# Rescheduling of the four engine streams, unchanged-tile stores moved to the scalar queue, and one fewer dense tile per image

A Trainium2 kernel in raw Bass, reviewed for correctness before it was run.

## The reference

~~~python
import numpy as np
import jax
import jax.numpy as jnp
def _softmax(x, axis=-1):
    return jax.nn.softmax(x, axis=axis)
def _gelu(x):
    return jax.nn.gelu(x, approximate=True)
def _silu(x):
    return jax.nn.silu(x)
def _sigmoid(x):
    return jax.nn.sigmoid(x)
def _layernorm(x, axis=-1, eps=1e-5):
    m = jnp.mean(x, axis=axis, keepdims=True)
    v = jnp.var(x, axis=axis, keepdims=True)
    return (x - m) / jnp.sqrt(v + eps)
def _scatter_add(tgt, idx, src, axis=0):
    return tgt.at[idx].add(src)
def _segment_sum(src, seg, n):
    return jax.ops.segment_sum(src, seg, n)
kernel_name = 'mk_conv_preact_d1_conv_nchw256_e681e6'
def setup_inputs(seed: int = 0):
    np.random.seed(seed)
    _w = jnp.asarray
    def _rec_inputs():
        import jax
        import jax.numpy as jnp
        _gk = jax.random.key(seed)
        x = 1.508e-05 + 1 * jax.random.normal(jax.random.fold_in(_gk, 1), (4, 256, 256, 256), jnp.float32)
        return x
    x = _rec_inputs()
    def _L0_conv_setup():
        import jax, jax.numpy as jnp
        import numpy as np
        N = 4
        C = 256
        H = 256
        W = 256
        P = 32
        W_GRAD = 0.5
        W_ACT = 0.5
        PROP = 0.5
        def _grad_mag(x):
            n, c, h, w = x.shape
            xf = x.reshape(n * c, 1, h, w)
            gx = jnp.array([[[[-1.0, 0.0, 1.0]]]], dtype=x.dtype)
            gy = jnp.array([[[[-1.0], [0.0], [1.0]]]], dtype=x.dtype)
            dn = ('NCHW', 'OIHW', 'NCHW')
            ex = jax.lax.conv_general_dilated(xf, gx, (1, 1), ((0, 0), (1, 1)), dimension_numbers=dn)
            ey = jax.lax.conv_general_dilated(xf, gy, (1, 1), ((1, 1), (0, 0)), dimension_numbers=dn)
            return (jnp.abs(ex) + jnp.abs(ey)).reshape(n, c, h, w)
        key = jax.random.key(seed)
        x = jax.random.normal(key, (N, C, H, W), dtype=jnp.float32)
        return {'x': x}
    _L0_conv_all = _L0_conv_setup()
    _L0_conv_in = {k: v for k, v in _L0_conv_all.items() if k in ()}
    del _L0_conv_all
    return {
        "x": x,
    }
def reference(x):
    import jax
    import jax.numpy as jnp
    def _L0_conv_ref(x):
        import jax, jax.numpy as jnp
        import numpy as np
        N = 4
        C = 256
        H = 256
        W = 256
        P = 32
        W_GRAD = 0.5
        W_ACT = 0.5
        PROP = 0.5
        def _grad_mag(x):
            n, c, h, w = x.shape
            xf = x.reshape(n * c, 1, h, w)
            gx = jnp.array([[[[-1.0, 0.0, 1.0]]]], dtype=x.dtype)
            gy = jnp.array([[[[-1.0], [0.0], [1.0]]]], dtype=x.dtype)
            dn = ('NCHW', 'OIHW', 'NCHW')
            ex = jax.lax.conv_general_dilated(xf, gx, (1, 1), ((0, 0), (1, 1)), dimension_numbers=dn)
            ey = jax.lax.conv_general_dilated(xf, gy, (1, 1), ((1, 1), (0, 0)), dimension_numbers=dn)
            return (jnp.abs(ex) + jnp.abs(ey)).reshape(n, c, h, w)
        n = x.shape[0]
        nh, nw = (H // P, W // P)
        num_patches = nh * nw
        k = max(1, int(PROP * C))
        s = W_GRAD * _grad_mag(x) + W_ACT * jnp.abs(x)
        sp = s.reshape(n, C, nh, P, nw, P).mean(axis=(3, 5))
        sp = sp.reshape(n, C, num_patches)
        order = jnp.argsort(-sp, axis=1)
        ranks = jnp.argsort(order, axis=1)
        mask = (ranks < k).astype(x.dtype)
        mask_sp = mask.reshape(n, C, nh, nw)[:, :, :, None, :, None]
        out = (x.reshape(n, C, nh, P, nw, P) * mask_sp).reshape(n, C, H, W)
        return out
    def _gn(v, G=32, eps=1e-5):
        B_, C_, H_, W_ = v.shape
        g = v.reshape(B_, G, C_ // G, H_, W_)
        m = jnp.mean(g, axis=(2, 3, 4), keepdims=True)
        s = jnp.var(g, axis=(2, 3, 4), keepdims=True)
        return ((g - m) / jnp.sqrt(s + eps)).reshape(v.shape)
    def _ln_c(v, eps=1e-6):
        m = jnp.mean(v, axis=1, keepdims=True)
        s = jnp.var(v, axis=1, keepdims=True)
        return (v - m) / jnp.sqrt(s + eps)
    def _ln_t(v, eps=1e-5):
        m = jnp.mean(v, axis=-1, keepdims=True)
        s = jnp.var(v, axis=-1, keepdims=True)
        return (v - m) / jnp.sqrt(s + eps)
    def _to_tokens(v):
        B_, C_, H_, W_ = v.shape
        return v.reshape(B_, C_, H_ * W_).transpose(0, 2, 1)
    def _from_tokens(t, like):
        B_, C_, H_, W_ = like.shape
        return t.transpose(0, 2, 1).reshape(B_, C_, H_, W_)
    x = x + _L0_conv_ref(_gn(x))
    return x
_drawn_inputs = setup_inputs
def setup_inputs(seed=0):
    import zlib
    import numpy as np
    out = dict(_drawn_inputs(seed))
    spreads = {}
    factors = {}
    for name, (base, spread) in spreads.items():
        noise = np.random.default_rng([zlib.crc32(name.encode()), seed]).standard_normal(out[name].shape)
        drawn = base * np.exp(spread * noise) if base else spread * noise
        out[name] = jnp.asarray(drawn.astype(out[name].dtype))
    for name, factor in factors.items():
        out[name] = (out[name] * factor).astype(out[name].dtype)
    return out
~~~

## The kernel before

This version passed the check below.

~~~python
import concourse.bass as bass
from concourse import mybir
from contextlib import ExitStack
FP32 = mybir.dt.float32
BF16 = mybir.dt.bfloat16
INT32 = mybir.dt.int32
UINT32 = mybir.dt.uint32
ALU = mybir.AluOpType
ACT = mybir.ActivationFunctionType
AX = mybir.AxisListType
IMAGES, CHANNELS, HEIGHT, WIDTH = 4, 256, 256, 256
GROUPS = 32
PATCH = 32
KEPT = CHANNELS // 2
EPS = 1e-5
PARTS = 128
BANDS = HEIGHT // PATCH
COLS = WIDTH // PATCH
TILE_CH = PARTS // BANDS
TILES = CHANNELS // TILE_CH
AREA = PATCH * PATCH
PIX = COLS * AREA
HALF = PIX // 2
HALF_COLS = COLS // 2
GROUP_PARTS = CHANNELS // GROUPS * BANDS
PATCHES = BANDS * COLS
ALL_TILES = IMAGES * TILES
LAST = TILES - 1
RING = 4
BN = 512
CHUNKS = PIX // BN
INSIDE = (PATCH - 2) * PATCH
FIRST_STEP = (CHANNELS - KEPT) // TILE_CH
STEPS = TILES - FIRST_STEP
DENSE_FROM = 12
COPIES = (2, 1, 1, 1, 1, 1, 1, 1, 1, 1, 1, 0, 0, 0, 0, 0)
COPIED_TILES = sum(COPIES) // 2
assert sum(COPIES) % 2 == 0 and COPIED_TILES <= FIRST_STEP
BLOCK = 4
SETS = 3
COLUMNS = STEPS * BANDS
BLOCKS = COLUMNS // BLOCK
STEP_BLOCKS = BANDS // BLOCK
ALL_BLOCKS = IMAGES * BLOCKS
LAG = FIRST_STEP + 2
PE_DOWN = 5
PE_SUMS = PE_DOWN + 1
POOL_DOWN = COLS - PE_DOWN
PLACES = 2
ACROSS = COLS - 1
MISSING = 2 * IMAGES * TILES * PARTS * COLS
ROWS = IMAGES * TILES * PARTS * COLS
LARGER, ENDS, MEANS, ACROSS_LAST, DOWN, CENTRED, ROWS_AT_EDGE, COLUMNS_AT_EDGE = range(8)
KINDS = 8
ORDER = "o0 a0 o1 v0 o2 a1 o3 p0 a2 v1 a3 a4 v2 a5 p1 a6 v3 a7 v4 p2 v5".split()
ORDER_DENSE = ("o0 a0 o1 v0 o2 a1 o3 p0 a2 v1 a3 d0 d1 v2 d2 d3 a4 p1 d4 a5 v3 d5 d6 a6 d7 v4 a7 p2 v5"
               .split())
def dense(tile):
    return tile % TILES >= DENSE_FROM
def dense_until(tile):
    return sum(dense(t) for t in range(tile + 1))
def steps_until(tile):
    return tile // TILES * STEPS + max(0, tile % TILES - FIRST_STEP + 1)
def copied_tile(tile):
    return 0 <= tile - (IMAGES - 1) * TILES < COPIED_TILES
def loads_until(tile):
    return tile // RING + (tile % RING != 0)
def stores_until(tile):
    return sum(0 if copied_tile(t) else 2 if dense(t) else 1 for t in range(tile % RING, tile + 1, RING))
def step_of_block(n):
    return n // BLOCKS * TILES + FIRST_STEP + n % BLOCKS // STEP_BLOCKS
def groupnorm_patch_topk(nc: bass.Bass, x: bass.AP, out: bass.AP):
    ctx = ExitStack()
    with ctx:
        def sb(name, shape, dt=FP32):
            return ctx.enter_context(nc.sbuf_tensor(name, shape, dt))
        def pb(name, shape, dt=FP32):
            return ctx.enter_context(nc.psum_tensor(name, shape, dt))
        def sem(name):
            return ctx.enter_context(nc.semaphore(name))
        ring = [sb(f"ring{b}", [PARTS, PIX]) for b in range(RING)]
        slots = [sb(f"slots{s}", [PARTS, BLOCK * AREA]) for s in range(SETS)]
        place = [sb(f"place{b}", [PARTS, INSIDE]) for b in range(PLACES)]
        edges = sb("edges", [PARTS, COLS, 2, PATCH])
        ends = sb("ends", [PARTS, COLS, PATCH, 2])
        thrown = sb("thrown", [PARTS, AREA], BF16)
        larger = [sb(f"larger{b}", [PARTS, INSIDE], BF16) for b in range(3)]
        plus = sb("plus", [PARTS, PARTS])
        minus = sb("minus", [PARTS, PARTS])
        from_above = sb("from_above", [PARTS, PARTS])
        from_below = sb("from_below", [PARTS, PARTS])
        at_top = sb("at_top", [PARTS, PARTS])
        at_bottom = sb("at_bottom", [PARTS, PARTS])
        averager = sb("averager", [PARTS, PARTS])
        same_channel = sb("same_channel", [PARTS, TILE_CH])
        same_band = sb("same_band", [PARTS, BANDS])
        same_band16 = sb("same_band16", [PARTS, BANDS], BF16)
        minus_half = sb("minus_half", [PARTS, 1])
        place_numbers = sb("place_numbers", [PATCHES, 1], INT32)
        first_row = sb("first_row", [PATCHES, 1])
        group_numbers = sb("group_numbers", [PARTS, 2, TILES], INT32)
        stats = sb("stats", [PARTS, CHUNKS, 6])
        record = [sb(f"record{b}", [PARTS, 3]) for b in range(RING)]
        all_sums = sb("sums", [PARTS, RING, KINDS, COLS])
        sums = [all_sums[:, b] for b in range(RING)]
        totals = sb("totals", [PARTS, COLS])
        spread = sb("spread", [PARTS, 1])
        away = sb("away", [PARTS, 1])
        var = sb("var", [PARTS, 1])
        rstd = sb("rstd", [PARTS, 1])
        newton = sb("newton", [PARTS, 1])
        correction = sb("correction", [PARTS, 1])
        scale = sb("scale", [PARTS, RING])
        factors = sb("factors", [PARTS, 2, 2, TILES])
        by_band = sb("by_band", [PARTS, BANDS, COLS])
        left = sb("left", [PATCHES, CHANNELS])
        largest = sb("largest", [PATCHES, 2, 8])
        picked = sb("picked", [PATCHES, TILE_CH], UINT32)
        picked_row = sb("picked_row", [PATCHES, TILE_CH])
        missing = sb("missing", [PATCHES, TILE_CH])
        picked_at = sb("picked_at", [PATCHES, COLS, TILE_CH])
        chosen = sb("chosen", [PATCHES, TILE_CH, BANDS], BF16)
        rows = sb("rows", [PARTS, COLUMNS], UINT32)
        group = sb("group", [PARTS, BANDS], UINT32)
        one_hot = sb("one_hot", [PARTS, BANDS, 2, TILES])
        selected = sb("selected", [PARTS, BANDS, 2, TILES])
        factor = sb("factor", [PARTS, COLUMNS])
        offset = sb("offset", [PARTS, COLUMNS])
        masked = sb("masked", [PARTS, COLS])
        coef = sb("coef", [PARTS, 2, 2, COLS])
        vertical = [pb(f"vertical{b}", [PARTS, AREA]) for b in range(3)]
        border_bank = pb("border_bank", [PARTS, 2 * WIDTH])
        rank_bank = pb("rank_bank", [PARTS, 512])
        score_bank = rank_bank[0:PATCHES, 0:TILE_CH]
        mask_bank = rank_bank[:, 16:16 + COLS]
        var_bank = rank_bank[:, 24:25]
        mean_bank = rank_bank[:, 25:26]
        picked_bank = rank_bank[:, 32:32 + BANDS]
        table_bank = rank_bank[:, 64:64 + 2 * GROUPS].rearrange("p (h k t) -> p h k t", h=2, k=2)
        constants = sem("constants")
        slots_cleared = sem("slots_cleared")
        first_loaded = [sem(f"first_loaded{k}") for k in range(4)]
        loaded = [sem(f"loaded{b}") for b in range(RING)]
        stored = [sem(f"stored{b}") for b in range(RING)]
        copied = sem("copied")
        stats_ready = sem("stats_ready")
        mean_ready = sem("mean_ready")
        minus_mean_ready = sem("minus_mean_ready")
        border_ready = sem("border_ready")
        border_free = sem("border_free")
        place_ready = sem("place_ready")
        place_free = sem("place_free")
        ends_ready = sem("ends_ready")
        ends_free = sem("ends_free")
        edges_ready = sem("edges_ready")
        edges_free = sem("edges_free")
        vertical_ready = sem("vertical_ready")
        vertical_free = sem("vertical_free")
        centred = sem("centred")
        recorded = sem("recorded")
        spread_ready = sem("spread_ready")
        var_ready = sem("var_ready")
        stable_var_ready = sem("stable_var_ready")
        scale_ready = sem("scale_ready")
        scale_step = sem("scale_step")
        by_band_ready = sem("by_band_ready")
        scores_moved = sem("scores_moved")
        order_ready = sem("order_ready")
        turned = sem("turned")
        rows_ready = sem("rows_ready")
        factors_ready = sem("factors_ready")
        coef_ready = sem("coef_ready")
        dense_finished = sem("dense_finished")
        gathered = [sem(f"gathered{s}") for s in range(SETS)]
        finished = sem("finished")
        scattered = [sem(f"scattered{s}") for s in range(SETS)]
        block = ctx.enter_context(nc.Block())
        CONSTANTS = 25
        x_rows = x.rearrange("t p (w f) -> (t p w) f", w=COLS)
        out_rows = out.rearrange("t p (w f) -> (t p w) f", w=COLS)
        def by_patch(buffer):
            return buffer[:].rearrange("p (w r c) -> p w r c", w=COLS, r=PATCH)
        def patch(buffer, w):
            return buffer[:, w * AREA:(w + 1) * AREA]
        def wait_loaded(engine, tile):
            if tile == 0:
                for part in first_loaded:
                    engine.wait_ge(part, 16)
            else:
                engine.wait_ge(loaded[tile % RING], 16 * loads_until(tile))
        def wait_summed(engine, tile):
            engine.wait_ge(vertical_free, PE_SUMS * (tile + 1))
        def slot(n, j):
            return slots[n % SETS][:, j * AREA:(j + 1) * AREA]
        def column(n, j):
            return n % BLOCKS * BLOCK + j
        def blocks_before(n):
            return n // SETS
        @block.gpsimd
        def _(pool):
            steps = [0]
            def make(ins):
                steps[0] += 1
                ins.then_inc(constants, 1)
                pool.wait_ge(constants, steps[0])
            def diagonal(columns, count, step, base, value):
                make(nc.gpsimd.affine_select(out=columns, in_=columns, compare_op=ALU.not_equal, fill=value,
                                             base=base, pattern=[[-step, count]], channel_multiplier=1))
            def bands(m, band):
                return m[:].rearrange("p (c b) -> p c b", b=BANDS)[:, :, band]
            make(nc.gpsimd.memset(minus_half[:], -0.5))
            make(nc.gpsimd.memset(all_sums[:], 0.0))
            make(nc.gpsimd.memset(factors[:], 0.0))
            make(nc.gpsimd.memset(same_channel[:], 1.0))
            make(nc.gpsimd.memset(averager[:], 0.0))
            make(nc.gpsimd.memset(plus[:], 0.0))
            for m in (minus, from_above, from_below, at_top, at_bottom):
                make(nc.gpsimd.memset(m[:], 0.0))
            for first in range(0, PARTS, GROUP_PARTS):
                make(nc.gpsimd.memset(averager[first:first + GROUP_PARTS, first:first + GROUP_PARTS],
                                      1.0 / GROUP_PARTS))
            diagonal(plus[:], PARTS, 1, 0, 1.0)
            diagonal(minus[:], PARTS, 1, 0, -1.0)
            diagonal(bands(at_top, 0), TILE_CH, BANDS, 0, 1.0)
            diagonal(bands(at_bottom, BANDS - 1), TILE_CH, BANDS, 1 - BANDS, 1.0)
            diagonal(from_above[:], PARTS, 1, 1, -1.0)
            diagonal(from_below[:], PARTS, 1, -1, -1.0)
            make(nc.gpsimd.memset(bands(from_above, 0), 0.0))
            make(nc.gpsimd.memset(bands(from_below, BANDS - 1), 0.0))
            make(nc.gpsimd.affine_select(out=same_channel[:], in_=same_channel[:], compare_op=ALU.is_ge, fill=0.0,
                                         base=0, pattern=[[-BANDS, TILE_CH]], channel_multiplier=1))
            make(nc.gpsimd.affine_select(out=same_channel[:], in_=same_channel[:], compare_op=ALU.is_ge, fill=0.0,
                                         base=BANDS - 1, pattern=[[BANDS, TILE_CH]], channel_multiplier=-1))
            make(nc.gpsimd.iota(place_numbers[:], pattern=[[0, 1]], base=0, channel_multiplier=1))
            make(nc.gpsimd.iota(group_numbers[:], pattern=[[1, 2], [2, TILES]], base=0, channel_multiplier=0))
            assert steps[0] == CONSTANTS, steps[0]
            def difference(tile, k):
                m = POOL_DOWN * tile + k
                if m >= PLACES:
                    pool.wait_ge(place_free, m - PLACES + 1)
                v = patch(ring[tile % RING], PE_DOWN + k)
                nc.gpsimd.tensor_tensor(place[m % PLACES][:], v[:, 2 * PATCH:], v[:, 0:INSIDE], ALU.subtract)\
                    .then_inc(place_ready, 1)
            def end_columns(tile):
                xs = by_patch(ring[tile % RING])
                if tile:
                    pool.wait_ge(ends_free, tile)
                nc.gpsimd.tensor_tensor(ends[:, 0:ACROSS], xs[:, 0:ACROSS, :, 0:2], xs[:, 0:ACROSS, :, PATCH - 2:],
                                        ALU.add).then_inc(ends_ready, 1)
            def columns_at_edge(tile):
                xs = by_patch(ring[tile % RING])
                nm = record[tile % RING][:, 2:3]
                between = edges[:].rearrange("p w k r -> p (w k r)")[:, PATCH:(2 * COLS - 1) * PATCH]
                if tile:
                    pool.wait_ge(edges_free, tile)
                nc.gpsimd.tensor_tensor(between.rearrange("p (w k r) -> p w r k", k=2, r=PATCH),
                                        xs[:, 1:, :, 0:2], xs[:, 0:COLS - 1, :, PATCH - 2:], ALU.subtract)
                nc.gpsimd.tensor_tensor(edges[:, 0, 0, :], xs[:, 0, :, 1], nm.broadcast_to([PARTS, PATCH]), ALU.add)
                nc.gpsimd.tensor_tensor(edges[:, COLS - 1, 1, :], xs[:, COLS - 1, :, PATCH - 2],
                                        nm.broadcast_to([PARTS, PATCH]), ALU.add).then_inc(edges_ready, 1)
            def gather_block(n):
                pool.wait_ge(rows_ready, steps_until(step_of_block(n)))
                if n >= SETS:
                    pool.wait_ge(scattered[n % SETS], 16 * BLOCK * blocks_before(n))
                for j in range(BLOCK):
                    row = rows[:, column(n, j):column(n, j) + 1]
                    nc.gpsimd.indirect_dma_start(slot(n, j), None, x_rows,
                                                 bass.IndirectOffsetOnAxis(ap=row, axis=0), bounds_check=ROWS - 1,
                                                 oob_is_err=False).then_inc(gathered[n % SETS], 16)
            def scatter_block(n):
                image, last = n // BLOCKS, step_of_block(n)
                if n % STEP_BLOCKS == 0:
                    stored_first = [t for t in range(last + 1) if t < last or not dense(t)]
                    for b in range(RING):
                        pool.wait_ge(stored[b], 16 * stores_until([t for t in stored_first if t % RING == b][-1]))
                    if n == BLOCKS * (IMAGES - 1):
                        pool.wait_ge(copied, 16 * sum(COPIES))
                pool.wait_ge(finished, n + 1)
                for j in range(BLOCK):
                    row = rows[:, column(n, j):column(n, j) + 1]
                    nc.gpsimd.indirect_dma_start(out_rows, bass.IndirectOffsetOnAxis(ap=row, axis=0),
                                                 slot(n, j), None, bounds_check=ROWS - 1,
                                                 oob_is_err=False).then_inc(scattered[n % SETS], 16)
            scale_steps = [0]
            def then(ins):
                scale_steps[0] += 1
                ins.then_inc(scale_step, 1)
                pool.wait_ge(scale_step, scale_steps[0])
            def partition_spread(tile):
                part_mean, part_var, nm = (record[tile % RING][:, k:k + 1] for k in range(3))
                pool.wait_ge(minus_mean_ready, tile + 1)
                then(nc.gpsimd.tensor_tensor(away[:], part_mean, nm, ALU.add))
                then(nc.gpsimd.tensor_tensor(newton[:], away[:], away[:], ALU.mult))
                nc.gpsimd.tensor_tensor(spread[:], newton[:], part_var, ALU.add).then_inc(spread_ready, 1)
            def scales(tile):
                nm = record[tile % RING][:, 2:3]
                now = scale[:, tile % RING:tile % RING + 1]
                made = factors[:, tile // TILES % 2, :, tile % TILES:tile % TILES + 1]
                pool.wait_ge(stable_var_ready, tile + 1)
                then(nc.gpsimd.tensor_tensor(rstd[:], var[:], minus_half[:], ALU.pow))
                then(nc.gpsimd.tensor_tensor(newton[:], rstd[:], rstd[:], ALU.mult))
                then(nc.gpsimd.tensor_tensor(correction[:], newton[:], var[:], ALU.mult))
                then(nc.gpsimd.tensor_scalar(newton[:], correction[:], -0.5, 1.5, ALU.mult, ALU.add))
                then(nc.gpsimd.tensor_tensor(now, rstd[:], newton[:], ALU.mult))
                nc.gpsimd.tensor_scalar(made[:, 0], now, 1.0, 1.0, ALU.mult, ALU.add)
                nc.gpsimd.tensor_tensor(made[:, 1], now, nm, ALU.mult).then_inc(scale_ready, 1)
            for tile in range(ALL_TILES):
                n = tile - LAG
                wait_loaded(pool, tile)
                partition_spread(tile)
                if n >= 2:
                    scatter_block(n - 2)
                difference(tile, 0)
                end_columns(tile)
                scales(tile)
                if n >= 0:
                    gather_block(n)
                difference(tile, 1)
                difference(tile, 2)
                columns_at_edge(tile)
                if tile == 1:
                    for s in range(SETS):
                        nc.gpsimd.memset(slots[s][:], 0.0).then_inc(slots_cleared, 1)
                    pool.wait_ge(slots_cleared, SETS)
            scatter_block(ALL_TILES - LAG - 2)
            for n in range(ALL_TILES - LAG, ALL_BLOCKS):
                gather_block(n)
                scatter_block(n - 1)
            scatter_block(ALL_BLOCKS - 1)
        @block.sync
        def _(sp):
            def load_tile(tile):
                b = tile % RING
                if tile >= RING:
                    before = tile - RING
                    sp.wait_ge(place_ready, POOL_DOWN * (before + 1))
                    sp.wait_ge(edges_free, before + 1)
                    wait_summed(sp, before)
                    sp.wait_ge(stored[b], 16 * stores_until(before))
                sp.dma_start(ring[b][:], x[tile]).then_inc(loaded[b], 16)
            def store_tile(tile):
                wait_loaded(sp, tile)
                sp.dma_start(out[tile], ring[tile % RING][:]).then_inc(stored[tile % RING], 16)
            def store_finished(tile):
                for h in range(2):
                    sp.wait_ge(dense_finished, 2 * (dense_until(tile) - 1) + h + 1)
                    sp.dma_start(out[tile, :, h * HALF:(h + 1) * HALF],
                                 ring[tile % RING][:, h * HALF:(h + 1) * HALF]).then_inc(stored[tile % RING], 16)
            copies = [(TILES * (IMAGES - 1) + h // 2, h % 2) for h in range(sum(COPIES))]
            def copy_half():
                tile, h = copies.pop(0)
                pixels = slice(h * HALF, (h + 1) * HALF)
                sp.dma_start(out[tile, :, pixels], x[tile, :, pixels]).then_inc(copied, 16)
            def store_early(tile):
                if tile < ALL_TILES and not (dense(tile) or copied_tile(tile)):
                    store_tile(tile)
            for quarter, signal in enumerate(first_loaded):
                part = slice(quarter * PIX // 4, (quarter + 1) * PIX // 4)
                sp.dma_start(ring[0][:, part], x[0, :, part]).then_inc(signal, 16)
            for tile in range(1, RING):
                load_tile(tile)
            for tile in range(RING - 2):
                store_early(tile)
            for tile in range(ALL_TILES):
                store_early(tile + RING - 2)
                if tile < TILES:
                    for _ in range(COPIES[tile]):
                        copy_half()
                if tile and dense(tile - 1):
                    store_finished(tile - 1)
                if RING <= tile + RING - 1 < ALL_TILES:
                    load_tile(tile + RING - 1)
            store_finished(ALL_TILES - 1)
            for b in range(RING):
                sp.wait_ge(stored[b], 16 * stores_until(ALL_TILES - RING + b))
            for s in range(SETS):
                sp.wait_ge(scattered[s], 16 * BLOCK * len(range(s, ALL_BLOCKS, SETS)))
            sp.wait_ge(copied, 16 * sum(COPIES))
        @block.tensor
        def _(pe):
            def mean(tile):
                pe.wait_ge(stats_ready, tile + 1)
                nc.tensor.matmul(mean_bank, averager[:], record[tile % RING][:, 0:1], start=True, stop=True)\
                    .then_inc(mean_ready, 1)
            def variance(tile):
                pe.wait_ge(spread_ready, tile + 1)
                nc.tensor.matmul(var_bank, averager[:], spread[:], start=True, stop=True).then_inc(var_ready, 1)
            def rows_at_edge(tile):
                xs = by_patch(ring[tile % RING])
                beyond = record[tile % RING][:, 2:3].broadcast_to([PARTS, WIDTH])
                top, bottom = border_bank[:, 0:WIDTH], border_bank[:, WIDTH:]
                if tile:
                    pe.wait_ge(border_free, tile)
                nc.tensor.matmul(border_bank[:], plus[:],
                                 xs.rearrange("p w r c -> p r w c")[:, 1:PATCH - 1:PATCH - 3],
                                 start=True, stop=False)
                nc.tensor.matmul(top, from_above[:], xs[:, :, PATCH - 1, :], start=False, stop=False)
                nc.tensor.matmul(bottom, from_below[:], xs[:, :, 0, :], start=False, stop=False)
                nc.tensor.matmul(top, at_top[:], beyond, start=False, stop=False)
                nc.tensor.matmul(bottom, at_bottom[:], beyond, start=False, stop=True).then_inc(border_ready, 1)
            def inner(tile, k):
                m = PE_SUMS * tile + k
                v = vertical[m % 3]
                if m >= 3:
                    pe.wait_ge(vertical_free, m - 2)
                for h in range(2):
                    if k < PE_DOWN:
                        xs = patch(ring[tile % RING], k)
                        first, end = ((0, AREA // 2), (AREA // 2, INSIDE))[h]
                        to, a, b = v[:, first:end], xs[:, first + 2 * PATCH:end + 2 * PATCH], xs[:, first:end]
                    else:
                        xs = by_patch(ring[tile % RING])[:, ACROSS, h * PATCH // 2:(h + 1) * PATCH // 2]
                        to = v[:, h * AREA // 2:h * AREA // 2 + INSIDE // 2]
                        a, b = xs[:, :, 2:], xs[:, :, 0:PATCH - 2]
                    nc.tensor.matmul(to, plus[:], a, start=True, stop=False)
                    done = nc.tensor.matmul(to, minus[:], b, start=False, stop=True)
                done.then_inc(vertical_ready, 1)
            def move_scores(tile):
                pe.wait_ge(by_band_ready, tile + 1)
                nc.tensor.matmul(score_bank, by_band[:].rearrange("p b w -> p (b w)"), same_channel[:],
                                 start=True, stop=True).then_inc(scores_moved, 1)
            def turn_order(tile):
                pe.wait_ge(order_ready, steps_until(tile))
                if dense(tile):
                    nc.tensor.matmul(mask_bank, chosen[:].rearrange("p c b -> p (c b)"), same_band16[0:PATCHES, :],
                                     start=True, stop=True)
                nc.tensor.matmul(picked_bank, picked_at[:].rearrange("p w k -> p (w k)"),
                                 same_channel[0:PATCHES, 0:BANDS], start=True, stop=True)
                for h in range(2):
                    first = h * GROUP_PARTS
                    last = nc.tensor.matmul(table_bank[:, h, :, 0:tile % TILES + 1],
                                            plus[:, first:first + 1].broadcast_to([PARTS, PARTS]),
                                            factors[:, tile // TILES % 2, :, 0:tile % TILES + 1],
                                            start=True, stop=True)
                last.then_inc(turned, 1)
            def turn_if_step(tile):
                if tile >= 0 and tile % TILES >= FIRST_STEP:
                    turn_order(tile)
            pe.wait_ge(constants, CONSTANTS)
            mean(0)
            for tile in range(ALL_TILES):
                wait_loaded(pe, tile)
                variance(tile)
                inner(tile, 0)
                if tile:
                    move_scores(tile - 1)
                inner(tile, 1)
                turn_if_step(tile - 1)
                inner(tile, 2)
                rows_at_edge(tile)
                inner(tile, 3)
                inner(tile, 4)
                if tile + 1 < ALL_TILES:
                    mean(tile + 1)
                inner(tile, 5)
            move_scores(ALL_TILES - 1)
            turn_if_step(ALL_TILES - 1)
        @block.scalar
        def _(act):
            def finish_place(n, j):
                q = column(n, j)
                if j == 0:
                    act.wait_ge(gathered[n % SETS], 16 * BLOCK * (blocks_before(n) + 1))
                    act.wait_ge(factors_ready, steps_until(step_of_block(n)))
                done = nc.scalar.activation(slot(n, j), slot(n, j), ACT.Identity, scale=factor[:, q:q + 1],
                                            bias=offset[:, q:q + 1])
                if j == BLOCK - 1:
                    done.then_inc(finished, 1)
            def finish_dense(tile, w):
                if w == 0:
                    act.wait_ge(coef_ready, dense_until(tile))
                v = patch(ring[tile % RING], w)
                made = coef[:, tile % 2]
                done = nc.scalar.activation(v, v, ACT.Identity, scale=made[:, 0, w:w + 1], bias=made[:, 1, w:w + 1])
                if w % HALF_COLS == HALF_COLS - 1:
                    done.then_inc(dense_finished, 1)
            def sums_of(tile, steps):
                r = tile % RING
                n = tile - LAG - 1
                buffer = ring[r]
                assert steps[-1] == f"v{PE_SUMS - 1}"
                if tile >= RING:
                    act.wait_ge(recorded, tile - RING + 1)
                for one in steps:
                    kind, k = one[0], int(one[1:])
                    if kind == "p":
                        m = POOL_DOWN * tile + k
                        w = PE_DOWN + k
                        act.wait_ge(place_ready, m + 1)
                        v = place[m % PLACES][:]
                        nc.scalar.activation(v, v, ACT.Abs, accum_out=sums[r][:, DOWN, w:w + 1])\
                            .then_inc(place_free, 1)
                    elif kind == "v":
                        m = PE_SUMS * tile + k
                        act.wait_ge(vertical_ready, m + 1)
                        if k < PE_DOWN:
                            v, to = vertical[m % 3][:, 0:INSIDE], sums[r][:, DOWN, k:k + 1]
                        else:
                            v = vertical[m % 3][:].rearrange("p (h f) -> p h f", h=2)[:, :, 0:INSIDE // 2]
                            to = sums[r][:, ACROSS_LAST, ACROSS:COLS]
                        nc.scalar.activation(v, v, ACT.Abs, accum_out=to).then_inc(vertical_free, 1)
                    elif kind == "a":
                        if k == 0:
                            act.wait_ge(minus_mean_ready, tile + 1)
                        if tile or k:
                            act.wait_ge(centred, COLS * tile + k)
                        nc.scalar.activation(thrown[:], patch(buffer, k), ACT.Abs, bias=record[r][:, 2:3],
                                             accum_out=sums[r][:, CENTRED, k:k + 1]).then_inc(centred, 1)
                    elif kind == "o":
                        if n >= 0:
                            finish_place(n, k)
                    else:
                        finish_dense(tile - 1, k)
            act.wait_ge(constants, CONSTANTS)
            for tile in range(ALL_TILES):
                sums_of(tile, ORDER_DENSE if tile and dense(tile - 1) else ORDER)
            for j in range(BLOCK):
                finish_place(ALL_TILES - LAG - 1, j)
            for w in range(COLS):
                finish_dense(ALL_TILES - 1, w)
            for n in range(ALL_TILES - LAG, ALL_BLOCKS):
                for j in range(BLOCK):
                    finish_place(n, j)
        @block.vector
        def _(dve):
            def settle():
                dve.drain()
            def statistics(tile, part):
                if tile >= ALL_TILES:
                    return
                buffer, r = ring[tile % RING], tile % RING
                if tile == 0:
                    dve.wait_ge(first_loaded[part], 16)
                elif part == 0:
                    wait_loaded(dve, tile)
                for k in range(part * CHUNKS // 4, (part + 1) * CHUNKS // 4):
                    nc.vector.bn_stats(stats[:, k, :], buffer[:, k * BN:(k + 1) * BN])
                if part == 3:
                    settle()
                    nc.vector.bn_aggr(record[r][:, 0:2], stats[:]).then_inc(stats_ready, 1)
                    nc.vector.tensor_reduce(sums[r][:, MEANS, 0:ACROSS],
                                            stats[:].rearrange("p (w k) (e s) -> p w k e s", k=2, e=2)
                                            [:, 0:ACROSS, :, :, 1], AX.XY, ALU.add)
            def minus_mean(tile):
                if tile < ALL_TILES:
                    dve.wait_ge(mean_ready, tile + 1)
                    nc.vector.tensor_scalar(record[tile % RING][:, 2:3], mean_bank, -1.0, None, ALU.mult)\
                        .then_inc(minus_mean_ready, 1)
            def inner_across(tile, patches):
                xs = by_patch(ring[tile % RING])
                settle()
                for w in patches:
                    nc.vector.scalar_tensor_tensor(out=larger[w % 3][:].rearrange("p (r c) -> p r c", r=PATCH),
                                                   in0=xs[:, w, :, 2:], scalar=0.0, in1=xs[:, w, :, 0:PATCH - 2],
                                                   op0=ALU.add, op1=ALU.max,
                                                   accum_out=sums[tile % RING][:, LARGER, w:w + 1])
            def end_columns(tile):
                dve.wait_ge(ends_ready, tile + 1)
                nc.vector.tensor_reduce(sums[tile % RING][:, ENDS, 0:ACROSS], ends[:, 0:ACROSS], AX.XY, ALU.add)\
                    .then_inc(ends_free, 1)
            def columns_at_edge(tile):
                dve.wait_ge(edges_ready, tile + 1)
                nc.vector.tensor_reduce(sums[tile % RING][:, COLUMNS_AT_EDGE, :], edges[:], AX.XY, ALU.add,
                                        apply_absolute_value=True).then_inc(edges_free, 1)
            def rows_at_edge(tile):
                dve.wait_ge(border_ready, tile + 1)
                nc.vector.tensor_reduce(sums[tile % RING][:, ROWS_AT_EDGE, :],
                                        border_bank[:].rearrange("p (a w c) -> p w a c", a=2, w=COLS), AX.XY, ALU.add,
                                        apply_absolute_value=True).then_inc(border_free, 1)
            def stable_variance(tile):
                dve.wait_ge(var_ready, tile + 1)
                if tile:
                    dve.wait_ge(scale_ready, tile)
                nc.vector.tensor_scalar(var[:], var_bank, EPS, None, ALU.add).then_inc(stable_var_ready, 1)
            def weigh(tile, kind, weight):
                these = sums[tile % RING][:, kind, 0:ACROSS]
                nc.vector.tensor_scalar(these, these, weight, None, ALU.mult)
            def total(tile):
                wait_summed(dve, tile)
                nc.vector.tensor_reduce(totals[:], sums[tile % RING].rearrange("p k w -> p w k"), AX.X, ALU.add)\
                    .then_inc(recorded, 1)
            def score(tile):
                r = tile % RING
                settle()
                dve.wait_ge(scale_ready, tile + 1)
                nc.vector.scalar_tensor_tensor(out=by_band[:],
                                               in0=totals[:].unsqueeze(1).broadcast_to([PARTS, BANDS, COLS]),
                                               scalar=scale[:, r:r + 1],
                                               in1=same_band[:].unsqueeze(2).broadcast_to([PARTS, BANDS, COLS]),
                                               op0=ALU.mult, op1=ALU.mult).then_inc(by_band_ready, 1)
            def keep_scores(tile):
                t = tile % TILES
                dve.wait_ge(scores_moved, tile + 1)
                nc.vector.tensor_scalar(left[:, t * TILE_CH:(t + 1) * TILE_CH], score_bank, 0.0, None, ALU.max)
            def pick(tile):
                image, t = tile // TILES, tile % TILES
                seen = left[:, 0:(t + 1) * TILE_CH]
                for k in range(2):
                    settle()
                    nc.vector.max(largest[:, k], seen)
                    settle()
                    nc.vector.max_index(picked[:, 8 * k:8 * k + 8], largest[:, k], seen)
                    nc.vector.match_replace(out=seen, in_to_replace=largest[:, k], in_values=seen, imm_value=-1.0)
                settle()
                nc.vector.tensor_scalar(picked_row[:], picked[:], float(PATCHES), first_row[:, 0:1], ALU.mult, ALU.add)
                if dense(tile):
                    nc.vector.tensor_scalar(missing[:], picked[:], float(t * TILE_CH), float(MISSING),
                                            ALU.is_ge, ALU.mult)
                    nc.vector.scalar_tensor_tensor(out=chosen[:],
                                                   in0=left[:, t * TILE_CH:(t + 1) * TILE_CH].unsqueeze(2)
                                                   .broadcast_to([PATCHES, TILE_CH, BANDS]),
                                                   scalar=0.0,
                                                   in1=same_channel[0:PATCHES, 0:BANDS].unsqueeze(1)
                                                   .broadcast_to([PATCHES, TILE_CH, BANDS]),
                                                   op0=ALU.is_lt, op1=ALU.mult)
                    settle()
                    nc.vector.tensor_tensor(picked_row[:], picked_row[:], missing[:], ALU.add)
                settle()
                nc.vector.tensor_tensor(picked_at[:],
                                        picked_row[:].unsqueeze(1).broadcast_to([PATCHES, COLS, TILE_CH]),
                                        same_band[0:PATCHES].unsqueeze(2).broadcast_to([PATCHES, COLS, TILE_CH]),
                                        ALU.mult).then_inc(order_ready, 1)
                if t == LAST and image + 1 < IMAGES:
                    nc.vector.tensor_scalar(first_row[:], first_row[:], float(CHANNELS * PATCHES), None, ALU.add)
            def choices(tile):
                image, t = tile // TILES, tile % TILES
                s = t - FIRST_STEP
                columns = slice(s * BANDS, (s + 1) * BANDS)
                dve.wait_ge(turned, steps_until(tile))
                if dense(tile):
                    made = coef[:, tile % 2]
                    shift = factors[:, image % 2, 1, t:t + 1]
                    if dense_until(tile) > 2:
                        dve.wait_ge(dense_finished, 2 * (dense_until(tile) - 2))
                    nc.vector.tensor_scalar(made[:, 0], mask_bank, scale[:, tile % RING:tile % RING + 1], 1.0,
                                            ALU.mult, ALU.add)
                    nc.vector.tensor_scalar(made[:, 1], mask_bank, shift, None, ALU.mult).then_inc(coef_ready, 1)
                last = (image - 1) * BLOCKS + (s + 1) * STEP_BLOCKS - 1
                if last >= 0:
                    for b in range(max(0, last - SETS + 1), last + 1):
                        dve.wait_ge(scattered[b % SETS], 16 * BLOCK * (blocks_before(b) + 1))
                nc.vector.tensor_copy(rows[:, columns], picked_bank).then_inc(rows_ready, 1)
                settle()
                nc.vector.tensor_scalar(group[:], rows[:, columns], 9, GROUPS - 1, ALU.logical_shift_right,
                                        ALU.bitwise_and)
                settle()
                shape = [PARTS, BANDS, 2, t + 1]
                nc.vector.tensor_tensor(one_hot[:, :, :, 0:t + 1],
                                        group[:].unsqueeze(2).unsqueeze(3).broadcast_to(shape),
                                        group_numbers[:, :, 0:t + 1].unsqueeze(1).broadcast_to(shape), ALU.is_equal)
                for kind, made in enumerate((factor, offset)):
                    settle()
                    nc.vector.tensor_tensor(selected[:, :, :, 0:t + 1], one_hot[:, :, :, 0:t + 1],
                                            table_bank[:, :, kind, 0:t + 1].unsqueeze(1).broadcast_to(shape), ALU.mult)
                    settle()
                    done = nc.vector.tensor_reduce(made[:, columns], selected[:, :, :, 0:t + 1], AX.XY, ALU.add)
                done.then_inc(factors_ready, 1)
            def step(tile):
                now, prev = tile < ALL_TILES, tile - 1
                ranked = prev >= 0 and prev % TILES >= FIRST_STEP
                if now:
                    inner_across(tile, (0, 1))
                    inner_across(tile, (2, 3))
                else:
                    settle()
                if prev >= 0:
                    total(prev)
                if now:
                    stable_variance(tile)
                if prev >= 0:
                    score(prev)
                statistics(tile + 1, 0)
                if prev >= 0:
                    keep_scores(prev)
                if ranked:
                    pick(prev)
                statistics(tile + 1, 1)
                if now:
                    inner_across(tile, (4, 5, 6))
                if ranked:
                    choices(prev)
                if now:
                    statistics(tile + 1, 2)
                    end_columns(tile)
                    statistics(tile + 1, 3)
                    rows_at_edge(tile)
                    minus_mean(tile + 1)
                    columns_at_edge(tile)
                    settle()
                    weigh(tile, LARGER, 2.0)
                    if tile + 1 < ALL_TILES:
                        weigh(tile + 1, MEANS, -2.0 * (BN // 2))
            for part in range(3):
                statistics(0, part)
            dve.wait_ge(constants, CONSTANTS)
            statistics(0, 3)
            settle()
            weigh(0, MEANS, -2.0 * (BN // 2))
            minus_mean(0)
            nc.vector.tensor_reduce(same_band[:], plus[:].rearrange("p (c b) -> p b c", b=BANDS), AX.X, ALU.add)
            nc.vector.tensor_copy(first_row[:], place_numbers[:])
            settle()
            nc.vector.tensor_copy(same_band16[:], same_band[:])
            for tile in range(ALL_TILES + 1):
                step(tile)
def kernel(**inputs):
    import numpy as _np
    import concourse.bacc as _bacc
    from concourse import mybir as _mybir
    from concourse.bass_utils import run_bass_kernel_spmd as _run
    nc = _bacc.Bacc("TRN2", target_bir_lowering=False, num_devices=1)
    a = inputs["x"]
    shape = a.shape
    split = (IMAGES, CHANNELS, BANDS, PATCH, COLS, PATCH)
    a = _np.ascontiguousarray(_np.asarray(a).reshape(split).transpose(0, 1, 2, 4, 3, 5))\
        .reshape(IMAGES * TILES, PARTS, PIX)
    x = nc.dram_tensor("in_x_dram", a.shape, _mybir.dt.from_np(a.dtype), kind="ExternalInput").ap()
    out = nc.dram_tensor("out_0_dram", a.shape, _mybir.dt.from_np(a.dtype), kind="ExternalOutput").ap()
    groupnorm_patch_topk(nc, x, out)
    r = _run(nc, [{"in_x_dram": a}], core_ids=[0])
    y = r.results[0]["out_0_dram"].reshape(IMAGES, CHANNELS, BANDS, COLS, PATCH, PATCH)
    return y.transpose(0, 1, 2, 4, 3, 5).reshape(shape)
~~~

## The change

The change rebalances the kernel so that no engine holds up the others. Tile 12 of each image goes through the store, gather and scatter path instead of being finished in SBUF. The plain stores of unchanged tiles move from the sync queue to the scalar queue, one tile ahead of the sums. The gather on GpSimd is issued earlier, and VectorE runs `choices` before most of its `inner_across` work so that rows and factors are published sooner.

~~~diff
--- before.py
+++ after.py
@@ -31,9 +31,9 @@
 CHUNKS = PIX // BN
 INSIDE = (PATCH - 2) * PATCH
 FIRST_STEP = (CHANNELS - KEPT) // TILE_CH
 STEPS = TILES - FIRST_STEP
-DENSE_FROM = 12
+DENSE_FROM = 13
 COPIES = (2, 1, 1, 1, 1, 1, 1, 1, 1, 1, 1, 0, 0, 0, 0, 0)
 COPIED_TILES = sum(COPIES) // 2
 assert sum(COPIES) % 2 == 0 and COPIED_TILES <= FIRST_STEP
 BLOCK = 4
@@ -51,10 +51,10 @@
 MISSING = 2 * IMAGES * TILES * PARTS * COLS
 ROWS = IMAGES * TILES * PARTS * COLS
 LARGER, ENDS, MEANS, ACROSS_LAST, DOWN, CENTRED, ROWS_AT_EDGE, COLUMNS_AT_EDGE = range(8)
 KINDS = 8
-ORDER = "o0 a0 o1 v0 o2 a1 o3 p0 a2 v1 a3 a4 v2 a5 p1 a6 v3 a7 v4 p2 v5".split()
-ORDER_DENSE = ("o0 a0 o1 v0 o2 a1 o3 p0 a2 v1 a3 d0 d1 v2 d2 d3 a4 p1 d4 a5 v3 d5 d6 a6 d7 v4 a7 p2 v5"
+ORDER = "a0 a1 v0 a2 a3 v1 p0 a4 s0 a5 v2 o0 a6 o1 v3 p1 o2 v4 p2 o3 a7 v5".split()
+ORDER_DENSE = ("a0 a1 v0 a2 a3 v1 p0 a4 s0 v2 d0 d1 d2 d3 v3 d4 d5 p1 d6 d7 v4 o0 o1 a5 o2 o3 p2 a6 a7 v5"
                .split())
 def dense(tile):
     return tile % TILES >= DENSE_FROM
 def dense_until(tile):
@@ -310,12 +310,12 @@
                 partition_spread(tile)
                 if n >= 2:
                     scatter_block(n - 2)
                 difference(tile, 0)
-                end_columns(tile)
-                scales(tile)
                 if n >= 0:
                     gather_block(n)
+                scales(tile)
+                end_columns(tile)
                 difference(tile, 1)
                 difference(tile, 2)
                 columns_at_edge(tile)
                 if tile == 1:
@@ -337,11 +337,8 @@
                     sp.wait_ge(edges_free, before + 1)
                     wait_summed(sp, before)
                     sp.wait_ge(stored[b], 16 * stores_until(before))
                 sp.dma_start(ring[b][:], x[tile]).then_inc(loaded[b], 16)
-            def store_tile(tile):
-                wait_loaded(sp, tile)
-                sp.dma_start(out[tile], ring[tile % RING][:]).then_inc(stored[tile % RING], 16)
             def store_finished(tile):
                 for h in range(2):
                     sp.wait_ge(dense_finished, 2 * (dense_until(tile) - 1) + h + 1)
                     sp.dma_start(out[tile, :, h * HALF:(h + 1) * HALF],
@@ -350,20 +347,14 @@
             def copy_half():
                 tile, h = copies.pop(0)
                 pixels = slice(h * HALF, (h + 1) * HALF)
                 sp.dma_start(out[tile, :, pixels], x[tile, :, pixels]).then_inc(copied, 16)
-            def store_early(tile):
-                if tile < ALL_TILES and not (dense(tile) or copied_tile(tile)):
-                    store_tile(tile)
             for quarter, signal in enumerate(first_loaded):
                 part = slice(quarter * PIX // 4, (quarter + 1) * PIX // 4)
                 sp.dma_start(ring[0][:, part], x[0, :, part]).then_inc(signal, 16)
             for tile in range(1, RING):
                 load_tile(tile)
-            for tile in range(RING - 2):
-                store_early(tile)
             for tile in range(ALL_TILES):
-                store_early(tile + RING - 2)
                 if tile < TILES:
                     for _ in range(COPIES[tile]):
                         copy_half()
                 if tile and dense(tile - 1):
@@ -473,8 +464,12 @@
                 made = coef[:, tile % 2]
                 done = nc.scalar.activation(v, v, ACT.Identity, scale=made[:, 0, w:w + 1], bias=made[:, 1, w:w + 1])
                 if w % HALF_COLS == HALF_COLS - 1:
                     done.then_inc(dense_finished, 1)
+            def store_unchanged(tile):
+                if tile < ALL_TILES and not (dense(tile) or copied_tile(tile)):
+                    wait_loaded(act, tile)
+                    act.dma_start(out[tile], ring[tile % RING][:]).then_inc(stored[tile % RING], 16)
             def sums_of(tile, steps):
                 r = tile % RING
                 n = tile - LAG - 1
                 buffer = ring[r]
@@ -505,8 +500,12 @@
                         if tile or k:
                             act.wait_ge(centred, COLS * tile + k)
                         nc.scalar.activation(thrown[:], patch(buffer, k), ACT.Abs, bias=record[r][:, 2:3],
                                              accum_out=sums[r][:, CENTRED, k:k + 1]).then_inc(centred, 1)
+                    elif kind == "s":
+                        if tile == 0:
+                            store_unchanged(0)
+                        store_unchanged(tile + 1)
                     elif kind == "o":
                         if n >= 0:
                             finish_place(n, k)
                     else:
@@ -659,9 +658,8 @@
                 now, prev = tile < ALL_TILES, tile - 1
                 ranked = prev >= 0 and prev % TILES >= FIRST_STEP
                 if now:
                     inner_across(tile, (0, 1))
-                    inner_across(tile, (2, 3))
                 else:
                     settle()
                 if prev >= 0:
                     total(prev)
@@ -674,13 +672,13 @@
                     keep_scores(prev)
                 if ranked:
                     pick(prev)
                 statistics(tile + 1, 1)
-                if now:
-                    inner_across(tile, (4, 5, 6))
                 if ranked:
                     choices(prev)
                 if now:
+                    inner_across(tile, (2, 3, 4))
+                    inner_across(tile, (5, 6))
                     statistics(tile + 1, 2)
                     end_columns(tile)
                     statistics(tile + 1, 3)
                     rows_at_edge(tile)
~~~

## The check

The check is the build for the chip, then a run in the instruction-level simulator with its race detector on. The run must end, and the outputs must be finite and agree with the reference within bounds. The ways it can end:

A. it passes
B. a data race: two accesses to the same memory (SBUF, PSUM or DRAM) that nothing orders, a PSUM bank conflict among them
C. a semaphore race: a wait that different increments can meet, or an increment or clear that is not ordered with a wait and can change what the wait sees
D. deadlock or hang: instructions wait on each other for ever, whether the build finds the cycle, the simulator stops, or the run times out
E. NaN or inf turns up in an output or on the way
F. wrong values: finite, but they differ from the reference by more than the check allows
G. a read of memory that was never written or still holds another tile's data, or an access out of bounds
H. the build refuses the kernel: no space, an operand or instruction that the hardware rules do not allow, or a check of the builder such as low-precision accumulation
I. the chip stops the program with an error

## The review, before the run

**`stored[b]` has two issuing queues (riskiest).** ACT now issues the unchanged stores (`act.dma_start(out[tile], ...)`) and SP still issues the dense halves.
- On ring 1 the order is tiles 1, 5, 9 (ACT), 13 (SP, two halves), 17 (ACT).
- ACT stores 17 only after `wait_loaded(act, 17)`. SP issued that load after `sp.wait_ge(stored[b], 16 * stores_until(before))` for tile 13, so successive increments are ordered.
- No wait uses a count between the two halves.
- Coverage: tile 0 and tile 1 are stored at tile 0's `s0`, and each later `s0` stores `tile + 1`. Both order strings hold `s0`. Tile 64 is cut by `tile < ALL_TILES`. Totals match `stores_until`, including copied tiles 48–53 with zero.

**Deadlock through ACT's new wait.** At tile T, `s0` waits for load T+1, issued at SP iteration T-2.
- That load needs place, edges, sums and store of tile T-3. If T-3 is dense, its `d7` ran in ACT tile T-2. All of this is earlier work.

**Deadlock through Pool's new order.** `gather_block(tile - 10)` now precedes `scales(tile)`.
- In the tightest case it needs `rows_ready` from `choices(tile-2)`, in DVE step tile-1.
- That step needs `scales(tile-2)`, `partition_spread(tile-1)` and PE's `turn_order(tile-2)`, never `scales(tile)` or `end_columns(tile)`.
- `scatter_block(tile-12)` waits for `o3` of ACT tile-1, now late in the order. Its prerequisites (`p2`, `v4`) come from Pool and PE work of tile-1. No cycle.

**ACT order strings.** Each has a0–a7, v0–v5, p0–p2 and o0–o3, ascending within each kind. The dense one also has d0–d7. Both end in `v5`, so `vertical_free` still covers `a7`'s read of the ring and the accumulators. `d0` waits `coef_ready`, which needs `turn_order`; that precedes `inner(tile, 2)` on PE and needs no later ACT step.

**`coef` with three dense tiles (least trusted place).** `coef[:, tile % 2]` no longer alternates across images: tiles 15 and 29 both use slot 1.
- `choices(29)` waits only for `dense_finished >= 4`, which is tiles 13 and 14. That count alone leaves tile 15's reads uncovered.
- They are covered elsewhere. Step 30 runs `total(29)` first, waiting `vertical_free >= 180`, which is `v5` of ACT tile 29. Tile 15's `d7` ran in ACT tile 16.
- Within an image, 13 and 15 share slot 1, and `choices(15)` waits for count 2, which is tile 13. Safe.

**`rank_bank` collisions.** Mean, variance, scores, mask, picks and tables share one PSUM bank.
- `variance` follows `minus_mean` through `spread_ready`.
- `move_scores` follows `stable_variance` through `by_band_ready`.
- `turn_order` follows `keep_scores` through `order_ready`.
- `mean(tile+1)` follows `choices` through `stats_ready`.
- The DVE move keeps these in the same relative order.

**VectorE hazards.** `larger[w % 3]` for groups (0,1), (2,3,4), (5,6) gives 0,1; 2,0,1; 2,0. These are distinct within each group, and each group starts with `settle()`. All seven columns are still produced before `weigh(tile, LARGER, 2.0)`. `total(prev)` still has one drain after the previous `weigh`. `choices` reads nothing freshly written by `pick` on DVE, and drains internally.

**Ring overwrites.** `load_tile` waits on `edges_free`, which follows every DVE and Pool reader, `end_columns` included through `ends_ready`. `finish_dense` writes only after `coef_ready`, following all other readers of that tile.

**DRAM order.** For step 12, `stored_first` now includes tile 12, so its scatter waits for the ACT store. Scatters from steps 14 and 15 into tile 13 wait for both halves. Copied tiles keep their wait.

**Place, ends, slots and vertical buffers.** Counts are unchanged: `place_free >= m-1`, `ends_free >= tile`, `scattered` for block n-3, `vertical_free >= m-2`.

**Numerics, shapes, space.** No allocation changed. Tile 12 takes the path tile 11 already uses. The scalar queue may issue an ordinary 128-partition store.

Chances: A 89%, B 4%, C 2%, D 2%, E 0.5%, F 1%, G 0.5%, H 0.5%, I 0.5%.

Forecast: A

## The result

The version passed the check. It also gave the right result on a Trainium2 chip.

## Which parts matter

Each of these was run through the same check:

- the change without its part at lines 35 to 35 (from `DENSE_FROM = 12`) of the kernel before: passed the check
- the change without its part at lines 341 to 356 (from `def store_tile(tile):`) of the kernel before: passed the check

## Why

The version passed the check, and each risky place is closed by a line of code.

**Three dense tiles against a two-slot `coef`.** With `DENSE_FROM = 13` the dense tiles are 13, 14, 15, 29, 30, 31 and so on. Tiles 15 and 29 therefore both use `coef[:, 1]`.
- `choices(29)` waits for `dense_finished` at 2 * (4 - 2) = 4, which covers tiles 13 and 14 only.
- The missing order comes from `total(29)`, earlier in the same VectorE step. `wait_summed` asks for `vertical_free` at 6 * 30 = 180, the `v5` of tile 29 on ScalarE.
- Tile 15's `d7` ran in ScalarE's trip 16, long before. With four dense tiles the slots alternated across images, and the direct wait was enough.

**`stored[b]` fed from two queues.** ScalarE issues unchanged stores and SP issues the dense halves.
- A later store into a ring slot needs its load, and that load follows `sp.wait_ge(stored[b], 16 * stores_until(before))`. Counts from the two queues therefore cannot mix.
- The two dense halves can be in flight together, but no wait uses the value between them.
- Ring 1 ends at 18 stores: 14 stored tiles, four of them dense and counted twice. `stores_until` gives the same number.

**ScalarE waiting for a load.** At trip T, `s0` waits for load T+1, which SP issues in its trip T-2. That load's waits are on work for tile T-3 and earlier tiles, including its store, none of which waits for ScalarE's trip T. No cycle forms. A store placed further ahead, at tile T+4 for instance, would wait on a load that needs ScalarE's own `v5` of trip T, and would hang (not run).

**GpSimd order.** `gather_block(tile - 10)` now stands before `scales(tile)`. Earlier in the same trip, `partition_spread(tile)` waits for `minus_mean_ready`. VectorE raises that late in step tile-1, after `choices(tile-2)`, so the gather's wait on `rows_ready` is already met. `scatter_block(tile - 12)` waits for `o3` of ScalarE's trip tile-1, which needs no GpSimd work of the present trip beyond that point.

**VectorE order.** `inner_across(tile, (0, 1))` stays before `total(prev)`, and its `settle()` separates the previous step's `weigh` from `total`. Moving that group down as well would have left `total` with no drain after `weigh` (not run). The groups `(2, 3, 4)` and `(5, 6)` use `larger` buffers 2, 0, 1 and 2, 0, with a drain before each group. One undivided group from 2 to 6 would write buffer 2 twice with no drain between (not run).

**Ring reuse.** Both order strings still end in `v5`, so `wait_summed` covers `a7`. `inner_across` still precedes `columns_at_edge`, so `edges_free` covers it.

**What the partial runs settle.** With `DENSE_FROM = 12` kept, the rest of the change passed, so the rescheduling holds with four dense tiles too. The other run is weaker. By the diff's line numbers, lines 341 to 356 hold the definitions of `store_tile` and `store_early`, while the loops that call `store_early` start at line 362. Restoring those lines alone adds functions that never run, so that run says nothing about the choice of queue. No run isolates the GpSimd move, the VectorE move or the order strings, and none removes the wait that protects `coef`.

## On a chip

This version also gave the right result on a Trainium2 chip, so what stays open includes other timings and inputs than those of that run. The page "DMA: Bandwidth & Descriptors" of the Trainium skill says that completion is not FIFO per issuing engine and that only the full increment means the data has landed. The code's waits on `stored` use full counts, and a later tile's store on the same semaphore starts only after a load that waited for the earlier full count, so by that page they do not depend on which queue finishes first.

## The review in hindsight

The forecast was right. The deciding step was the work on `coef`: "`choices(29)` waits only for `dense_finished >= 4`, which is tiles 13 and 14". The review did not stop at that gap. It found the second order through `total(29)` and `vertical_free >= 180`. Stopping at the first half would have led to a forecast of a data race.

The count of which engine issues each store on ring 1 was also sound, as was the check that one drain remains between `weigh` and `total(prev)`.

The GpSimd argument is correct but longer than it needs to be. It traces what `choices(tile-2)` depends on. The wait on `minus_mean_ready` in `partition_spread(tile)` already places that step in the past.

## What to carry to other kernels

When the number of items that rotate through a fixed set of buffers changes, write out the buffer index of each item across the outer loop's boundary. A wait of the form "two items ago" may stop naming the last user of the slot, and then the order must come from elsewhere, as here from another wait. When a store moves to another engine's queue, check that the waits on its semaphore use full counts, that no store beyond a waited count can start before that count is reached, and that the new engine's wait for the load does not depend on its own later work. When a partial run is offered as evidence, check that the restored lines are still called.
